# A change to a kernel

A Trainium2 kernel in raw Bass. Each change is traced through the code before it is run; then its result is given, and at the end why.

## The inputs

From the reference program:

~~~python
kernel_name = 'mk_conv_seq_d1_conv_nhwc512_0f6552'
_drawn_inputs = setup_inputs
def setup_inputs(seed: int = 0):
    np.random.seed(seed)
    _w = jnp.asarray
    def _rec_inputs():
        import jax
        import jax.numpy as jnp
        _gk = jax.random.key(seed)
        x = -0.0001748 + 1 * jax.random.normal(jax.random.fold_in(_gk, 1), (16, 30, 30, 512), jnp.float32)
        return x
    x = _rec_inputs()
    def _L0_conv_setup():
        import jax, jax.numpy as jnp
        import numpy as np
        D_MODEL = 512
        NUM_HEADS = 8
        BIAS_SIZE = 2 * 30 - 1
        LN_EPS = 1e-05
        def _spatial_bias_matrix(spatial_bias, H, W):
            idx = jnp.arange(H * W)
            hh, ww = (idx // W, idx % W)
            dist = jnp.abs(hh[:, None] - hh[None, :]) + jnp.abs(ww[:, None] - ww[None, :])
            return spatial_bias[:, 0][dist]
        key = jax.random.key(seed)
        ks = jax.random.split(key, 12)
        d = D_MODEL
        s = 1.0 / np.sqrt(d)
        inp = {'x': jax.random.normal(ks[0], (16, 30, 30, d), dtype=jnp.float32), 'wq': jax.random.normal(ks[1], (d, d), dtype=jnp.float32) * s, 'bq': jnp.zeros((d,), jnp.float32), 'wk': jax.random.normal(ks[2], (d, d), dtype=jnp.float32) * s, 'bk': jnp.zeros((d,), jnp.float32), 'wv': jax.random.normal(ks[3], (d, d), dtype=jnp.float32) * s, 'bv': jnp.zeros((d,), jnp.float32), 'wo': jax.random.normal(ks[4], (d, d), dtype=jnp.float32) * s, 'bo': jnp.zeros((d,), jnp.float32), 'ln_gamma': jnp.ones((d,), jnp.float32), 'ln_beta': jnp.zeros((d,), jnp.float32), 'spatial_bias': jax.random.normal(ks[5], (BIAS_SIZE, BIAS_SIZE), dtype=jnp.float32) * 0.02}
        return inp
    _L0_conv_all = _L0_conv_setup()
    _L0_conv_in = {k: v for k, v in _L0_conv_all.items() if k in ('wq', 'bq', 'wk', 'bk', 'wv', 'bv', 'wo', 'bo', 'ln_gamma', 'ln_beta', 'spatial_bias', )}
    del _L0_conv_all
    return {
        "x": x,
        "L0_conv_wq": _L0_conv_in["wq"],
        "L0_conv_bq": _L0_conv_in["bq"],
        "L0_conv_wk": _L0_conv_in["wk"],
        "L0_conv_bk": _L0_conv_in["bk"],
        "L0_conv_wv": _L0_conv_in["wv"],
        "L0_conv_bv": _L0_conv_in["bv"],
        "L0_conv_wo": _L0_conv_in["wo"],
        "L0_conv_bo": _L0_conv_in["bo"],
        "L0_conv_ln_gamma": _L0_conv_in["ln_gamma"],
        "L0_conv_ln_beta": _L0_conv_in["ln_beta"],
        "L0_conv_spatial_bias": _L0_conv_in["spatial_bias"],
    }
def setup_inputs(seed=0):
    import zlib
    import numpy as np
    out = dict(_drawn_inputs(seed))
    spreads = {'L0_conv_bq': (0.0, 0.8),
     'L0_conv_bk': (0.0, 2.0),
     'L0_conv_bv': (0.0, 0.1),
     'L0_conv_bo': (0.0, 0.1),
     'L0_conv_ln_gamma': (1.0, 0.2),
     'L0_conv_ln_beta': (0.0, 0.1)}
    factors = {'L0_conv_spatial_bias': 39.002}
    for name, (base, spread) in spreads.items():
        noise = np.random.default_rng([zlib.crc32(name.encode()), seed]).standard_normal(out[name].shape)
        drawn = base * np.exp(spread * noise) if base else spread * noise
        out[name] = jnp.asarray(drawn.astype(out[name].dtype))
    for name, factor in factors.items():
        out[name] = (out[name] * factor).astype(out[name].dtype)
    return out
~~~

## The kernel

This version passes the check below. Parts that the changes do not touch are left out, as marked.

~~~python
from contextlib import ExitStack
import concourse.bass as bass
from concourse import mybir
F32 = mybir.dt.float32
F32R = mybir.dt.float32r
ALU = mybir.AluOpType
ACT = mybir.ActivationFunctionType
B, GRID, D, HEADS = 16, 30, 512, 8
S = GRID * GRID
DK = D // HEADS
ROWS = 4
TT = ROWS * GRID
NT = -(-S // TT)
SP_ = NT * TT
LAST = S - (NT - 1) * TT
# ... lines 16 to 28 stand in the diff
TERMS = [(0, 0), (0, 1), (1, 0)]
QUERY, KEY = 0, 1
AHEAD = 3
EXP_AHEAD = 2
NORM_AHEAD = 1
BUFS = 4
PIECES = [(KEY, 0), (KEY, 1), (QUERY, 0), (QUERY, 1)]
# ... lines 36 to 45 left out
    return out
PLAN = [
    piece_steps(1, {6: 2, 7: 2, 8: 4, 10: 4, 11: 4}),
    piece_steps(2, {1: 2, 2: 1, 3: 1, 5: 2, 6: 1, 7: 1, 8: 2, 9: 2, 10: 2, 11: 2}),
    piece_steps(3, {1: 2, 2: 1, 3: 1, 5: 2, 6: 1, 7: 1, 8: 2, 9: 2, 10: 2, 11: 2}),
# ... lines 51 to 57 stand in the diff
    work = []
    p, v = divmod(u, PER_PAIR)
    if p == PAIRS - 1 and last and v > PER_GROUP and v % PER_GROUP in (1, 2):
        work += [("final", 2 * (v // PER_GROUP) - 2 + v % PER_GROUP - 1)]
    if p == 0:
        if v < NT // 2:
            work += [("value", 2 * v), ("value", 2 * v + 1)]
        if v % PER_GROUP == 1 and not first:
            work += [("out", v // 2), ("out", v // 2 + 1)]
    if not (p == PAIRS - 1 and last):
        work += PLAN[p].get(v, [])
    if u in XT_UNITS and not last:
        work += [("xt", XT_UNITS.index(u))]
    return work
PROLOGUE = [("first_xt", t) for t in range(NT)] + [("steps", 0, j, 0, KT) for j in range(len(PIECES))]
def bank_of(use):
    if use[0] == "xt":
        return 0
    if use[0] == "piece":
        return PIECE_BANKS[use[1]][use[2]]
    return use[1] % 2
def uses_of(works, bank=None):
# ... lines 80 to 85 left out
    return [w for w in uses if bank is None or bank_of(w) == bank]
def works_of(units, first=False, last=False):
    return [w for u in units for w in background(u, first, last)]
def his_of(uses):
    return sum(2 if w[0] == "piece" else 1 if w[0] in ("xt", "first_xt") else 0 for w in uses)
def counts(bank):
    lots = [uses_of(PROLOGUE, bank), uses_of(works_of(range(UNITS), first=True), bank),
# ... lines 93 to 95 left out
class Image:
    xt = "xt"
    def __init__(self, b, first=False, last=False):
        self.b, self.first, self.last = b, first, last
    def start(self, bank, what):
        before, in_first, in_middle = COUNTS[bank][what]
# ... lines 102 to 104 left out
    def use(self, use):
        bank = bank_of(use)
        return self.start(bank, 0) + self.uses(bank).index(use)
    def hi(self, use):
        bank = bank_of(use)
        uses = self.uses(bank)
        return self.start(bank, 1) + his_of(uses[:uses.index(use)])
    def uses_before_unit(self, u, bank):
        return self.start(bank, 0) + len(uses_of(works_of(range(u), self.first, self.last), bank))
    def unit(self, u):
        return self.b * UNITS + u
class Prologue:
    b, first, last = -1, True, False
    xt = "first_xt"
    def use(self, use):
        return uses_of(PROLOGUE, bank_of(use)).index(use)
    def hi(self, use):
        uses = uses_of(PROLOGUE, bank_of(use))
        return his_of(uses[:uses.index(use)])
def images(eng, body):
    body(Image(0, first=True))
    with eng.Fori(1, B - 1) as b:
        body(Image(b))
    body(Image(B - 1, last=True))
def attention_layernorm(nc, x, wq, bq, wk, bk, wv, bv, wo, bo, gamma, beta, spatial_bias, out):
    x_t = x.rearrange("b h w d -> b (h w) d")
    out_t = out.rearrange("b h w d -> b (h w) d")
    with ExitStack() as ctx:
        def sb(name, shape, dt=F32):
            return ctx.enter_context(nc.sbuf_tensor(name, shape, dt))
        def sem(name):
            return ctx.enter_context(nc.semaphore(name))
        def dram(name, shape, dt):
            return nc.dram_tensor(name, shape, dt, kind="Internal").ap()
        wqk_split = dram("wqk_split", [PAIRS, 128, 2, 2, KT, 128], F32)
        bias_grid = dram("bias_grid", [BIAS + 2, BIAS], F32)
        bias_by_w = dram("bias_by_w", [GRID, BIAS + 2, GRID], F32)
        wqk_sb = sb("wqk_sb", [128, 2, KT, 128], F32R)
        wv_sb = sb("wv_sb", [128, 2, KT, D], F32R)
        wo_sb = sb("wo_sb", [128, 2, KT, D], F32R)
        window = sb("window", [TT, WIN, GRID])
# ... lines 146 to 155 stand in the diff
        x_nat = y = tokens
        bv_all = sb("bv_all", [TT, D])
        bo_all = sb("bo_all", [TT, D])
        gamma_all = sb("gamma_all", [TT, D])
        beta_all = sb("beta_all", [TT, D])
# ... lines 161 to 177 stand in the diff
        wq_split = ctx_t[:, :, :, 0:D]
        s_ps = ctx.enter_context(nc.psum_tensor("s_ps", [128, 2, 2, 512], F32))
        t_ps = ctx.enter_context(nc.psum_tensor("t_ps", [128, 2, 512], F32))
        pv_ps = ctx.enter_context(nc.psum_tensor("pv_ps", [128, 512], F32))
        spare_ps = ctx.enter_context(nc.psum_tensor("spare_ps", [128, 512], F32))
# ... lines 183 to 196 left out
        window_in = sem("window_in")
        cleared = sem("cleared")
        ident_zero = sem("ident_zero")
        ident_ok = sem("ident_ok")
        scores_full = sem("scores_full")
        scores_min = sem("scores_min")
        exp_done = sem("exp_done")
        inv_done = sem("inv_done")
# ... lines 205 to 207 left out
        t0_moved = sem("t0_moved")
        t1_moved = sem("t1_moved")
        pv_full = sem("pv_full")
        ctx_hi = sem("ctx_hi")
        ctx_lo = sem("ctx_lo")
        bank_full = [sem("spare_full"), sem("side_full")]
        bank_hi = [sem("spare_hi"), sem("side_hi")]
        bank_free = [sem("spare_free"), sem("side_free")]
# ... lines 216 to 224 left out
        mean_done = sem("mean_done")
        eps_done = sem("eps_done")
# ... lines 227 to 232 left out
        def rows(t):
            return LAST if t == NT - 1 else TT
        banks = [spare_ps, pv_ps]
        def halves(ap):
            return ap.rearrange("p (a c) -> p a c", a=2)
# ... lines 238 to 244 stand in the diff
            cols = slice(PIECES[j][1] * HALF, PIECES[j][1] * HALF + HALF)
            for head in range(2):
                a, c = DK * head, DK * (1 - head)
                eng.dma_start(k_sb[c:c + DK, p % 2, head, :, cols].bitcast(F32),
                              k_sb[a:a + DK, p % 2, head, :, cols].bitcast(F32)).then_inc(k_copied, 16)
        def y_of(t, final):
            return last_tokens[0:rows(t), t, :] if final else y[0:rows(t), t % 2, :]
        @block.sync
        def _(sp):
            sp.dma_start(raw[0], wk.rearrange("(t p) n -> p t n", p=128)).then_inc(wk_raw, 16)
            sp.dma_start(line_raw[:, :], spatial_bias[:, 0:1].rearrange("a b -> b a"),
                         allow_slow_non_contiguous=True).then_inc(line_in, 16)
            for t in range(NT):
                sp.dma_start(first_x(t)[0:rows(t), :], x_t[0, t * TT:t * TT + rows(t), :]).then_inc(first_x_in[t], 16)
            sp.dma_start(raw[1], wq.rearrange("(t p) n -> p t n", p=128)).then_inc(wq_raw, 16)
            for dst, src in ((bk_col, bk), (bq_col, bq)):
                sp.dma_start(dst[:, :], src.rearrange("(t p) -> p t", p=128), allow_slow_non_contiguous=True
                             ).then_inc(columns_in, 16)
            sp.wait_ge(grid_made, 5)
            sp.dma_start(bias_grid, grid).then_inc(grid_kept, 16)
            for kind, src, kept, split in ((KEY, wk_split, wk_kept, 2), (QUERY, wq_split, wq_kept, 3)):
                sp.wait_ge(w_lo, split)
                for part in range(2):
                    for p in range(PAIRS):
                        sp.dma_start(wqk_split[p, :, kind, part, :, :],
                                     src[:, part, :, 128 * p:128 * p + 128].bitcast(F32)
                                     ).then_inc(kept, 16)
            for r, w in zip(raw, (wv, wo)):
                sp.dma_start(r, w.rearrange("(t p) n -> p t n", p=128)).then_inc(wvo_raw, 16)
            sp.wait_ge(grid_kept, 16)
            windows = bass.AP(tensor=bias_grid.tensor, offset=bias_grid.offset + GRID - 1,
                              ap=[[BIAS, BIAS + 2], [-1, GRID], [1, GRID]])
# ... lines 277 to 285 stand in the diff
            def load_x(b, t):
                sp.dma_start(x_nat[0:rows(t), t % 2, :], x_t[b, t * TT:t * TT + rows(t), :]).then_inc(x_in[t % 2], 16)
            def load_residual(b, t):
                sp.dma_start(y[0:rows(t), t % 2, :], x_t[b, t * TT:t * TT + rows(t), :]
                             ).then_inc(res_in[t % 2], 16)
# ... lines 291 to 293 left out
            def store(b, g):
                for t in (2 * g, 2 * g + 1):
                    sp.wait_ge(shifted, NT * b + t + 1)
                    sp.dma_start(out_t[b, t * TT:t * TT + rows(t), :], tokens[0:rows(t), t % 2, :]
                                 ).then_inc(stored[t % 2], 16)
                if g + 1 < NT // 2:
                    for i in range(2):
                        sp.wait_ge(stored[i], 16 * (NT // 2 * b + g + 1))
                        load_residual(b, 2 * g + 2 + i)
            def store_final(t):
                sp.wait_ge(shifted, NT * (B - 1) + t + 1)
                sp.dma_start(out_t[B - 1, t * TT:t * TT + rows(t), :], y_of(t, True)).then_inc(stored[t % 2], 16)
            def body(im):
                for u in range(UNITS):
                    if im.last and u == (PAIRS - 1) * PER_PAIR:
                        use = ("piece", PAIRS - 1, len(PIECES) - 1)
                        sp.wait_ge(bank_full[bank_of(use)], im.use(use) + 1)
                        for t in range(NT):
                            sp.dma_start(y_of(t, True), x_t[B - 1, t * TT:t * TT + rows(t), :]
                                         ).then_inc(res_in[t % 2], 16)
                    for work in background(u - 3, im.first, im.last) if u > 3 else []:
                        if work[0] == "final":
# ... lines 316 to 322 stand in the diff
                            copy_keys(sp, im, work[1], work[2])
                    if not im.last:
                        if u == XT_UNITS[0] - 8:
                            for t in range(2):
                                if im.first:
                                    sp.wait_ge(bank_full[t], COUNTS[t][0][0])
                                else:
                                    sp.wait_ge(stored[t], 16 * (NT // 2) * im.b)
                                    sp.nop(nofuse=True)
                                load_x(im.b + 1, t)
                        t = u - XT_UNITS[0] - 1
                        if 0 <= t < NT - 2:
                            sp.wait_ge(bank_full[0], im.use(("xt", t)) + 1)
                            load_x(im.b + 1, t + 2)
                        if t == NT - 1:
                            sp.wait_ge(bank_full[0], im.use(("xt", t)) + 1)
                            sp.nop(nofuse=True)
            images(sp, body)
            for u in range(UNITS - 3, UNITS + 1):
                for work in background(u, False, True):
                    if work[0] == "final":
                        store_final(work[1])
            for i in range(2):
                sp.wait_ge(stored[i], 16 * (NT // 2) * B)
        @block.tensor
        def _(pe):
            def xt_tile(im, t):
                bank, n = bank_of((im.xt, t)), im.use((im.xt, t))
                if not isinstance(n, int) or n:
                    pe.wait_ge(bank_free[bank], n)
                if isinstance(im, Prologue):
# ... lines 354 to 358 left out
                n_rows = rows(t) if isinstance(im, Prologue) else TT
                for k in range(KT):
                    last = pe.transpose(banks[bank][:, k * TT:k * TT + n_rows], tile[0:n_rows, 128 * k:128 * k + 128],
                                        ident[0:n_rows, 0:n_rows])
                last.then_inc(bank_full[bank], 1)
            def bank_wait(im, u, use):
                bank, n = bank_of(use), im.use(use)
# ... lines 366 to 377 stand in the diff
                for k in range(k0, k1):
                    for i, (a, c) in enumerate(TERMS):
                        last = pe.matmul(banks[bank][:, 0:HALF], wqk_sb[:, a, k, :],
                                         xt[:, c, k, half * HALF:half * HALF + HALF],
                                         start=(k == 0 and i == 0), stop=(k == KT - 1 and i == PARTS - 1))
                if k1 == KT:
                    last.then_inc(bank_full[bank], 1)
            def value_tile(im, u, t):
                bank_wait(im, u, ("value", t))
                if t == 0 and im.first:
                    pe.wait_ge(w_lo, 5)
                for k in range(KT):
                    for i, (a, c) in enumerate(TERMS):
                        last = pe.matmul(banks[t % 2][0:TT, :], xt[:, a, k, t * TT:t * TT + TT], wv_sb[:, c, k, :],
                                         start=(k == 0 and i == 0), stop=(k == KT - 1 and i == PARTS - 1))
                last.then_inc(bank_full[t % 2], 1)
            def out_tile(im, u, work):
                t = work[1]
                bank_wait(im, u, work)
                if work == ("out", 0):
                    pe.wait_ge(ctx_lo, GROUPS * im.b)
                if work[0] == "final" and t % 2 == 0:
                    pe.wait_ge(ctx_lo, GROUPS * (B - 1) + (PAIRS - 1) * NT // 2 + t // 2 + 1)
                for k in range(PAIRS):
                    for i, (a, c) in enumerate(TERMS):
                        last = pe.matmul(banks[t % 2][0:TT, :], ctx_t[:, a, k, t * TT:t * TT + TT], wo_sb[:, c, k, :],
                                         start=(k == 0 and i == 0), stop=(k == PAIRS - 1 and i == PARTS - 1))
                last.then_inc(bank_full[t % 2], 1)
            def scores(im, u, pieces_of):
                p, v = divmod(u % UNITS, PER_PAIR)
                t, head = divmod(v, 2)
                unit = im.unit(u)
                if v == 0:
                    for j in (2, 3):
                        use = ("piece", p, j)
                        pe.wait_ge(bank_free[bank_of(use)], pieces_of.use(use) + 1)
                    pair = PAIRS * im.b + u // PER_PAIR
# ... lines 415 to 442 stand in the diff
                if not isinstance(group, int) or group:
                    pe.wait_ge(ctx_lo, group)
                p = g // (NT // 2)
                n = GW if (g + 1) % (NT // 2) else GW - (TT - LAST)
                for k in range(NT):
                    for head in range(2):
                        f = (2 * p + head) * DK
                        last = pe.matmul(pv_ps[DK * head:DK * head + DK, 0:n], values[0:TT, k, f:f + DK],
                                         prob_t[:, head, k, 0:n], start=(k == 0), stop=(k == NT - 1),
                                         skip_group_check=True)
                last.then_inc(pv_full, 1)
            pe.wait_ge(ident_ok, 1)
            pro = Prologue()
            for work in PROLOGUE:
                if work[0] == "first_xt":
# ... lines 458 to 475 stand in the diff
                        elif work[0] == "steps":
                            steps(im, u, *work[1:])
                        elif work[0] == "value":
                            value_tile(im, u, work[1])
# ... lines 480 to 482 left out
            end = Image(B - 1, last=True)
            context(end, GROUPS - 1, end.uses_before_unit(UNITS, 1))
            for work in background(UNITS, False, True):
                out_tile(end, UNITS, work)
        @block.scalar
        def _(act):
            def weight_hi(dst, src, scale=1.0):
                nc.scalar.activation(dst, src, ACT.Copy, scale=scale).then_inc(w_hi, 1)
# ... lines 491 to 495 left out
            def xt_hi(im, t):
                m, bank = rows(t), bank_of((im.xt, t))
                act.wait_ge(bank_full[bank], im.use((im.xt, t)) + 1)
                nc.scalar.activation(xt[:, 0, :, t * TT:t * TT + m],
                                     banks[bank][:, 0:KT * TT].rearrange("p (k t) -> p k t", k=KT)[:, :, 0:m],
                                     ACT.Copy).then_inc(bank_hi[bank], 1)
            def piece_hi(im, p, j):
                kind, half = PIECES[j]
                cols = slice(half * HALF, half * HALF + HALF)
                bank = bank_of(("piece", p, j))
                act.wait_ge(bank_full[bank], im.use(("piece", p, j)) + 1)
                for head in range(2):
                    a = DK * head
                    dst = q_sb[a:a + DK, p % 2, head, cols] if kind == QUERY else k_sb[a:a + DK, p % 2, head, 0, cols]
                    bias = (bq_col if kind == QUERY else bk_col)[a:a + DK, p:p + 1]
                    nc.scalar.activation(dst, banks[bank][a:a + DK, 0:HALF], ACT.Identity, bias=bias
                                         ).then_inc(bank_hi[bank], 1)
                if half and not (im.last and p == PAIRS - 1 and kind == QUERY):
                    load_wqk(im, *((p, QUERY) if kind == KEY else ((p + 1) % PAIRS, KEY)))
# ... lines 515 to 535 stand in the diff
                nc.scalar.activation(ctx_t[:, 0, p, c:c + n], pv_ps[:, 0:n], ACT.Copy).then_inc(ctx_hi, 1)
            def load_wqk(im, p, kind):
                split = wqk_split[p, :, kind]
                if isinstance(im, Prologue) and kind == QUERY:
                    split = wq_split[:, :, :, 0:128].bitcast(F32)
# ... lines 541 to 544 left out
            act.wait_ge(wk_kept, 16 * 2 * PAIRS)
# ... lines 546 to 553 left out
            act.wait_ge(bq_scaled, 1)
            for j in range(2, 4):
                act.wait_ge(wq_kept, 16 * 2 * PAIRS)
                piece_hi(pro, 0, j)
            for u in range(EXP_AHEAD):
# ... lines 559 to 566 stand in the diff
                    for work in background(u, im.first, im.last):
                        if work[0] == "xt":
                            xt_hi(im, work[1])
                    if not (im.last and u + EXP_AHEAD >= UNITS):
                        exponentials(im, u + EXP_AHEAD)
                    for work in background(u, im.first, im.last):
# ... lines 573 to 575 left out
            context_hi(Image(B - 1, last=True), GROUPS - 1)
        @block.vector
        def _(dve):
            dve.wait_ge(line_in, 16)
            nc.vector.memset(grid[:, 0:2 * BIAS], 0.0).then_inc(grid_made, 1)
            pitch = grid.ap[0][0]
            centre = (GRID + 1) * BIAS + GRID - 1
# ... lines 583 to 595 stand in the diff
            weight_lo(1, wqk_sb[:, 1, :, :], wqk_sb[:, 0, :, :], raw[0][:, :, 0:128], 1.0)
            dve.wait_ge(w_lo, 1)
            dve.nop(nofuse=True).then_inc(wqk_in, 16)
            weight_lo(2, wk_split[:, 1], wk_split[:, 0], raw[0], 1.0)
            weight_lo(3, wq_split[:, 1], wq_split[:, 0], raw[1], -float(DK) ** -0.5)
# ... lines 601 to 603 left out
            def xt_lo(im, t):
                m, bank = rows(t), bank_of((im.xt, t))
                dve.wait_ge(bank_hi[bank], im.hi((im.xt, t)) + 1)
                nc.vector.tensor_tensor(xt[:, 1, :, t * TT:t * TT + m],
                                        banks[bank][:, 0:KT * TT].rearrange("p (k t) -> p k t", k=KT)[:, :, 0:m],
                                        xt[:, 0, :, t * TT:t * TT + m].bitcast(F32), ALU.subtract
                                        ).then_inc(bank_free[bank], 1)
            def piece_lo(im, p, j):
                kind, half = PIECES[j]
                cols = slice(half * HALF, half * HALF + HALF)
                for head in range(2):
                    a, c = DK * head, DK * (1 - head)
                    bank = bank_of(("piece", p, j))
                    dve.wait_ge(bank_hi[bank], im.hi(("piece", p, j)) + head + 1)
                    if kind == QUERY:
                        hi, lo = q_sb[a:a + DK, p % 2, head, cols], q_sb[c:c + DK, p % 2, head, cols]
                    else:
                        hi, lo = k_sb[a:a + DK, p % 2, head, 0, cols], k_sb[a:a + DK, p % 2, head, 1, cols]
                    bias = (bq_col if kind == QUERY else bk_col)[a:a + DK, p:p + 1]
                    nc.vector.scalar_tensor_tensor(out=lo, in0=banks[bank][a:a + DK, 0:HALF], scalar=bias,
                                                   in1=hi.bitcast(F32), op0=ALU.add, op1=ALU.subtract
                                                   ).then_inc(bank_free[bank] if head else lo_a, 1)
# ... lines 626 to 632 stand in the diff
            def biased_scores(im, u):
                unit = im.unit(u)
                t = u % PER_PAIR // 2
                dve.wait_ge(scores_full, unit + 1)
# ... lines 637 to 655 stand in the diff
                dve.wait_ge(ctx_hi, GROUPS * im.b + g + 1)
                nc.vector.tensor_tensor(ctx_t[:, 1, p, c:c + n], pv_ps[:, 0:n],
                                        ctx_t[:, 0, p, c:c + n].bitcast(F32), ALU.subtract).then_inc(ctx_lo, 1)
            def out_sum(im, work):
                t, final = work[1], work[0] == "final"
                y = y_of(t, final)
                i, m, n = t % 2, rows(t), NT * (im.b if final else im.b - 1) + t + 1
                use = im.use(work)
                dve.wait_ge(bank_full[i], use + 1)
                dve.wait_ge(res_bias, n)
                nc.vector.tensor_tensor(y, banks[i][0:m, :], y, ALU.add).then_inc(bank_free[i], 1)
                dve.wait_ge(bank_free[i], use + 1)
# ... lines 668 to 671 left out
            def out_norm(b, t, final=False):
                i, m, n = t % 2, rows(t), NT * b + t + 1
                y = y_of(t, final)
                dve.wait_ge(rstd_done, n)
                nc.vector.tensor_scalar(y, y, mean_var[0:m, i, 0:1], rstd[0:m, i:i + 1],
                                        ALU.subtract, ALU.mult).then_inc(normed, 1)
# ... lines 678 to 680 left out
            nc.vector.memset(prob[:, :, S:SP_], 0.0).then_inc(cleared, 1)
            for j in range(2):
                piece_lo(pro, 0, j)
            weight_lo(4, wv_sb[:, 1, :, :], wv_sb[:, 0, :, :], raw[0], 1.0)
            weight_lo(5, wo_sb[:, 1, :, :], wo_sb[:, 0, :, :], raw[1], 1.0)
            dve.wait_ge(w_lo, 5)
            nc.vector.memset(values[:, NT - 1, :], 0.0).then_inc(cleared, 1)
# ... lines 688 to 695 stand in the diff
                invert_sum(Image(0, first=True), u)
# ... lines 697 to 710 stand in the diff
                    for work in works:
                        if work[0] == "xt":
                            xt_lo(im, work[1])
                    for work in works:
                        if work[0] == "steps" and work[4] == KT:
# ... lines 716 to 718 left out
                        elif work[0] in ("out", "final"):
                            out_sum(im, work)
                    for work in background(u - 1, im.first, im.last) if u else []:
                        if work[0] == "final":
                            out_norm(B - 1, work[1], final=True)
                    if not im.first and u % PER_GROUP == 2 and u < PER_PAIR:
                        for t in (u // 2 - 1, u // 2):
                            out_norm(im.b - 1, t)
            images(dve, body)
            context_lo(Image(B - 1, last=True), GROUPS - 1)
            for work in background(UNITS, False, True):
                out_sum(Image(B - 1, last=True), work)
            for work in background(UNITS, False, True):
                out_norm(B - 1, work[1], final=True)
# ... lines 733 to 740 stand in the diff
            pool.wait_ge(small_in, 16 * 4)
            def add_bias(t, final=False):
                y = y_of(t, final)
                nc.gpsimd.tensor_tensor(y, y, bo_all[0:rows(t), :], ALU.add).then_inc(res_bias, 1)
            def reciprocal_std(b, t):
                i, m, n = t % 2, rows(t), NT * b + t + 1
                pool.wait_ge(mean_done, n)
                nc.gpsimd.tensor_tensor(var_eps[0:m, i:i + 1], mean_var[0:m, i, 1:2], eps_col[0:m, :], ALU.add
                                        ).then_inc(eps_done, 1)
                pool.wait_ge(eps_done, n)
                nc.gpsimd.tensor_tensor(rstd[0:m, i:i + 1], var_eps[0:m, i:i + 1], minus_half[0:m, :], ALU.pow
                                        ).then_inc(rstd_done, 1)
            def scale_shift(b, t, final=False):
                m, n, y = rows(t), NT * b + t + 1, y_of(t, final)
# ... lines 755 to 757 left out
                nc.gpsimd.tensor_tensor(y, y, beta_all[0:m, :], ALU.add).then_inc(shifted, 1)
            with pool.Fori(0, B - 1) as b:
# ... lines 760 to 768 left out
            for i in range(2):
                pool.wait_ge(res_in[i], 16 * (NT // 2) * B)
            for t in range(NT):
                add_bias(t, final=True)
# ... lines 773 to 780 left out
class Before:
    def __init__(self, im):
        self.b = im.b - 1
# ... lines 784 to 800 left out
~~~

## The check

Each version is built for the chip and then run in the instruction-level simulator with its race detector on. The run must end, and the outputs must be finite and agree with the reference within bounds. A version can fail by a data race, a semaphore race, a deadlock, NaN or inf, wrong values, a read of memory that it has not written, or a refusal by the build. The simulator fills memory that was never written with NaN and refuses most reads of bytes that still belong to an earlier tile.

## Change 1, to the kernel above

~~~diff
--- before.py
+++ after.py
@@ -16,13 +16,16 @@
 HALF = S // 2
 KT = D // 128
 PAIRS = HEADS // 2
-UNITS = PAIRS * NT * 2
-PER_PAIR = NT * 2
+PER_PAIR = NT * 2 - 1
+UNITS = PAIRS * PER_PAIR
 GROUPS = PAIRS * NT // 2
 PER_GROUP = 4
+TAIL = PER_PAIR - 1
+HEAD_ROWS = 64
+TAIL_ROWS = HEAD_ROWS + LAST
 GW = 2 * TT
 BIAS = 2 * GRID - 1
-WIN = 2 * NT * ROWS - ROWS - 2
+WIN = 2 * (NT - 1) * ROWS - 2
 EPS = 1e-5
 BIG = 3.0e38
 PARTS = 3
@@ -51,7 +54,15 @@
     piece_steps(0, {1: 2, 2: 2, 5: 2, 6: 1, 7: 1, 8: 2, 9: 2, 10: 2, 11: 2}),
 ]
 PIECE_BANKS = [(1, 0, 1, 0), (0, 1, 1, 0), (0, 0, 1, 0), (0, 0, 1, 0)]
-XT_UNITS = list(range(3 * PER_PAIR - 4, 3 * PER_PAIR + 4))
+XT_UNITS = list(range(3 * PER_PAIR - 3, 3 * PER_PAIR + 5))
+def group_of(u):
+    return u // PER_PAIR * (NT // 2) + u % PER_PAIR // PER_GROUP
+def ends_group(u):
+    return u % PER_PAIR % PER_GROUP == 0
+def units_of_groups(g):
+    return g // (NT // 2) * PER_PAIR + g % (NT // 2) * PER_GROUP
+def unit_rows(u):
+    return TAIL_ROWS if u % PER_PAIR == TAIL else TT
 def background(u, first, last):
     if u == UNITS:
         return [("final", NT - 2), ("final", NT - 1)] if last else []
@@ -146,10 +157,11 @@
         with nc.sbuf_tensor("last_tokens", [TT, NT, D], F32) as last_tokens:
             pass
         xt = sb("xt", [128, 2, KT, SP_], F32R)
+        tail_window = sb("tail_window", [128, GRID, GRID])
         values = sb("values", [128, NT, D])
         q_sb = sb("q_sb", [128, 2, 2, SP_], F32R)
         k_sb = sb("k_sb", [128, 2, 2, 2, S], F32R)
-        prob = sb("prob", [TT, BUFS, SP_])
+        prob = sb("prob", [TAIL_ROWS, BUFS, SP_])
         prob_t = sb("prob_t", [TT, 2, NT, GW])
         ctx_t = sb("ctx_t", [128, 2, PAIRS, SP_], F32R)
         tokens = sb("tokens", [TT, 2, D])
@@ -161,17 +173,17 @@
         bq_col = sb("bq_col", [128, PAIRS])
         bk_col = sb("bk_col", [128, PAIRS])
         ident = sb("ident", [128, 128])
-        row_min = sb("row_min", [TT, 4])
-        row_sum = sb("row_sum", [TT, 4])
-        row_inv = sb("row_inv", [TT, 4])
+        row_min = sb("row_min", [TAIL_ROWS, 4])
+        row_sum = sb("row_sum", [TAIL_ROWS, 4])
+        row_inv = sb("row_inv", [TAIL_ROWS, 4])
         stats = sb("stats", [TT, 2, 6])
         mean_var = sb("mean_var", [TT, 2, 2])
         var_eps = sb("var_eps", [TT, 2])
         rstd = sb("rstd", [TT, 2])
-        minus_half = sb("minus_half", [TT, 1])
-        eps_col = sb("eps_col", [TT, 1])
-        line_raw = sb("line_raw", [1, BIAS])
-        grid = prob_t[0:1, :, :, :].rearrange("p h a b -> p (h a b)")[:, 0:(BIAS + 2) * BIAS]
+        constants = sb("constants", [TT, 2])
+        minus_half, eps_col = constants[:, 0:1], constants[:, 1:2]
+        flat = prob_t[0:1, :, :, :].rearrange("p h a b -> p (h a b)")
+        grid, line_raw = flat[:, 0:(BIAS + 2) * BIAS], flat[:, (BIAS + 2) * BIAS:(BIAS + 3) * BIAS]
         raw = [values[:, 0:KT, :], values[:, KT:2 * KT, :]]
         wk_split = k_sb[:, :, :, :, :].rearrange("p b h q s -> p (b h q s)")[:, 0:2 * KT * D].rearrange(
             "p (a k n) -> p a k n", a=2, k=KT)
@@ -238,7 +250,7 @@
         def first_x(t):
             if t < 2:
                 return x_nat[:, t, :]
-            return prob[:, :, :].rearrange("p b s -> p (b s)")[:, (t - 2) * D:(t - 1) * D]
+            return prob[0:TT, :, :].rearrange("p b s -> p (b s)")[:, (t - 2) * D:(t - 1) * D]
         def copy_keys(eng, im, p, j):
             use = ("piece", p, j)
             eng.wait_ge(bank_free[bank_of(use)], im.use(use) + 1)
@@ -277,9 +289,15 @@
             sp.dma_start(bias_by_w.rearrange("w h v -> h w v"), windows, allow_slow_non_contiguous=True).then_inc(by_w_kept, 16)
             sp.wait_ge(by_w_kept, 16)
             for hh in range(ROWS):
-                r0 = ROWS - 1 - hh
+                r0 = 2 * ROWS - 1 - hh
                 sp.dma_start(window[hh * GRID:(hh + 1) * GRID, :, :], bias_by_w[:, r0:r0 + WIN, :]
                              ).then_inc(window_in, 16)
+            sp.wait_ge(cleared, 1)
+            for head in range(2):
+                for hh in range(LAST // GRID):
+                    row, r0 = HEAD_ROWS * head + GRID * hh, ROWS - 1 - hh
+                    sp.dma_start(tail_window[row:row + GRID, :, :], bias_by_w[:, r0:r0 + GRID, :]
+                                 ).then_inc(window_in, 16)
             for dst, src in ((bv_all, bv), (bo_all, bo), (gamma_all, gamma), (beta_all, beta)):
                 sp.dma_start(dst[:, :], src.rearrange("(a d) -> a d", a=1).broadcast_to([TT, D])
                              ).then_inc(small_in, 16)
@@ -316,7 +334,7 @@
                             store_final(work[1])
                     if u == 0 and not im.first:
                         residuals(im.b - 1, 0)
-                    if not im.first and u % PER_GROUP == 3 and u < PER_PAIR:
+                    if not im.first and u % PER_GROUP == 3 and u <= PER_PAIR:
                         store(im.b - 1, u // PER_GROUP)
                     for work in background(u - 1, im.first, im.last) if u else []:
                         if work[0] == "steps" and work[4] == KT and PIECES[work[2]][0] == KEY:
@@ -366,12 +384,16 @@
                 if not isinstance(n, int) or n:
                     pe.wait_ge(bank_free[bank], n)
                 if bank == 1 and u is not None and not (im.first and u < PER_GROUP):
-                    pe.wait_ge(ctx_lo, GROUPS * im.b + u // PER_GROUP)
+                    pe.wait_ge(ctx_lo, GROUPS * im.b + group_of(u))
             def steps(im, u, p, j, k0, k1):
                 kind, half = PIECES[j]
                 bank = bank_of(("piece", p, j))
                 if k0 == 0:
                     bank_wait(im, u, ("piece", p, j))
+                    if p == 0:
+                        for t in range(NT // 2 * half + 2, NT // 2 * half + 4):
+                            use = (im.xt, t)
+                            pe.wait_ge(bank_free[bank_of(use)], im.use(use) + 1)
                     if half == 0:
                         pe.wait_ge(wqk_in, 32 * (PAIRS * (im.b + 1 if p == 0 else im.b) + p)
                                    + (16 if kind == KEY else 32))
@@ -415,28 +437,32 @@
                     pe.wait_ge(k_copied, 64 * (pair + 1))
                 if not isinstance(unit, int) or unit >= 2:
                     pe.wait_ge(scores_min, unit - 1)
+                blocks = [(head, t * TT, TT)] if v < TAIL else [(1, t * TT - HEAD_ROWS, TAIL_ROWS), (0, t * TT, HEAD_ROWS)]
                 for half in range(2):
-                    for part in range(2):
-                        last = pe.matmul(s_ps[0:TT, u % 2, half, 0:HALF],
-                                         q_sb[:, p % 2, head, t * TT:t * TT + TT],
-                                         k_sb[:, p % 2, head, part, half * HALF:half * HALF + HALF],
-                                         start=(part == 0), stop=(part == 1))
+                    for head, q0, n in blocks:
+                        for part in range(2):
+                            last = pe.matmul(s_ps[0:n, u % 2, half, 0:HALF],
+                                             q_sb[:, p % 2, head, q0:q0 + n],
+                                             k_sb[:, p % 2, head, part, half * HALF:half * HALF + HALF],
+                                             start=(part == 0), stop=(part == 1), skip_group_check=v == TAIL)
                 last.then_inc(scores_full, 1)
             def transposes(im, u):
                 unit = im.unit(u)
                 pe.wait_ge(prob_done, unit + 1)
+                n = unit_rows(u)
                 for k in range(NT):
                     if k % 4 == 0 and (not isinstance(unit, int) or unit):
                         pe.wait_ge((t0_moved, t1_moved)[k // 4], unit)
-                    last = pe.transpose(t_ps[0:TT, k // 4, k % 4 * TT:k % 4 * TT + TT],
-                                        prob[:, u % BUFS, k * TT:k * TT + TT], ident[0:TT, 0:TT])
+                    last = pe.transpose(t_ps[0:TT, k // 4, k % 4 * 128:k % 4 * 128 + n],
+                                        prob[0:n, u % BUFS, k * TT:k * TT + TT], ident[0:n, 0:n])
                     if k == 3:
                         last.then_inc(t0_full, 1)
                 last.then_inc(t1_full, 1)
             def context(im, g, side_uses):
                 group = GROUPS * im.b + g
-                pe.wait_ge(t0_moved, PER_GROUP * (group + 1))
-                pe.wait_ge(t1_moved, PER_GROUP * (group + 1))
+                units = UNITS * im.b + units_of_groups(g + 1)
+                pe.wait_ge(t0_moved, units)
+                pe.wait_ge(t1_moved, units)
                 pe.wait_ge(bank_free[1], side_uses)
                 if g == 0:
                     pe.wait_ge(bank_free[0], im.use(("value", NT - 2)) + 1)
@@ -458,18 +484,18 @@
                     xt_tile(pro, work[1])
                 else:
                     steps(pro, None, *work[1:])
-            pe.wait_ge(cleared, 5)
+            pe.wait_ge(cleared, 6)
             for u in range(AHEAD):
                 scores(Image(0, first=True), u, pro)
             def body(im):
                 for u in range(UNITS):
-                    if u % PER_GROUP == 0 and u:
-                        context(im, u // PER_GROUP - 1, im.uses_before_unit(u, 1))
+                    if not (im.last and u + AHEAD >= UNITS):
+                        scores(im, u + AHEAD, im)
+                    if ends_group(u) and u:
+                        context(im, group_of(u) - 1, im.uses_before_unit(u, 1))
                     if u == 0 and not im.first:
                         context(Before(im), GROUPS - 1, im.uses_before_unit(0, 1))
                     transposes(im, u)
-                    if not (im.last and u + AHEAD >= UNITS):
-                        scores(im, u + AHEAD, im)
                     for work in background(u, im.first, im.last):
                         if work[0] == "xt":
                             xt_tile(im, work[1])
@@ -515,21 +541,25 @@
             def exponentials(im, u):
                 unit = im.unit(u)
                 act.wait_ge(scores_min, unit + 1)
-                s = u % 4
-                nc.scalar.activation(prob[:, u % BUFS, 0:S], prob[:, u % BUFS, 0:S], ACT.Exp, scale=-1.0,
-                                     bias=row_min[:, s:s + 1], accum_out=row_sum[:, s:s + 1]).then_inc(exp_done, 1)
+                s, n = u % 4, unit_rows(u)
+                nc.scalar.activation(prob[0:n, u % BUFS, 0:S], prob[0:n, u % BUFS, 0:S], ACT.Exp, scale=-1.0,
+                                     bias=row_min[0:n, s:s + 1], accum_out=row_sum[0:n, s:s + 1]).then_inc(exp_done, 1)
             def move_transposes(im, u):
                 t, head = divmod(u % PER_PAIR, 2)
                 unit = im.unit(u)
-                c, m = t % 2 * TT, rows(t)
+                c = t % 2 * TT
                 for half, (full, moved) in enumerate(((t0_full, t0_moved), (t1_full, t1_moved))):
                     act.wait_ge(full, unit + 1)
-                    group = GROUPS * im.b + u // PER_GROUP
-                    if half == 0 and u % PER_GROUP == 0 and (not isinstance(group, int) or group):
+                    group = GROUPS * im.b + group_of(u)
+                    if half == 0 and ends_group(u) and (not isinstance(group, int) or group):
                         act.wait_ge(pv_full, group)
-                    nc.scalar.activation(prob_t[:, head, 4 * half:4 * half + 4, c:c + m],
-                                         t_ps[0:TT, half, 0:4 * TT].rearrange("p (k t) -> p k t", k=4)[:, :, 0:m],
-                                         ACT.Copy).then_inc(moved, 1)
+                    if t < NT - 1:
+                        dst = prob_t[:, head, 4 * half:4 * half + 4, c:c + TT]
+                        src = t_ps[0:TT, half, :].rearrange("p (k t) -> p k t", k=4)[:, :, 0:TT]
+                    else:
+                        dst = prob_t[:, :, 4 * half:4 * half + 4, c:c + LAST]
+                        src = t_ps[0:TT, half, :].rearrange("p (k h t) -> p h k t", k=4, h=2)[:, :, :, 0:LAST]
+                    nc.scalar.activation(dst, src, ACT.Copy).then_inc(moved, 1)
             def context_hi(im, g):
                 p, c, n = group_columns(g)
                 act.wait_ge(pv_full, GROUPS * im.b + g + 1)
@@ -559,8 +589,8 @@
                 exponentials(Image(0, first=True), u)
             def body(im):
                 for u in range(UNITS):
-                    if u % PER_GROUP == 0 and u:
-                        context_hi(im, u // PER_GROUP - 1)
+                    if ends_group(u) and u:
+                        context_hi(im, group_of(u) - 1)
                     if u == 0 and not im.first:
                         context_hi(Before(im), GROUPS - 1)
                     move_transposes(im, u)
@@ -583,13 +613,14 @@
             for n, (sh, sw) in enumerate(((1, 1), (1, -1), (-1, 1), (-1, -1))):
                 quadrant = bass.AP(tensor=grid.tensor, offset=grid.offset + centre,
                                    ap=[[pitch, 1], [sh * BIAS, GRID], [sw, GRID]])
-                by_distance = bass.AP(tensor=line_raw[:, :].tensor, offset=0, ap=[[BIAS, 1], [1, GRID], [1, GRID]])
+                by_distance = bass.AP(tensor=line_raw.tensor, offset=line_raw.offset, ap=[[pitch, 1], [1, GRID], [1, GRID]])
                 dve.wait_ge(grid_made, n + 1)
                 nc.vector.tensor_scalar(quadrant, by_distance, -1.0, None, ALU.mult).then_inc(grid_made, 1)
             def weight_lo(n, dst, hi, src, scale):
                 dve.wait_ge(w_hi, n)
                 nc.vector.scalar_tensor_tensor(out=dst, in0=src, scalar=scale, in1=hi.bitcast(F32), op0=ALU.mult,
                                                op1=ALU.subtract).then_inc(w_lo, 1)
+            nc.vector.memset(tail_window[:, :, :], 0.0).then_inc(cleared, 1)
             nc.vector.memset(q_sb[:, :, :, S:SP_].bitcast(F32), 0.0).then_inc(cleared, 1)
             nc.vector.memset(xt[:, :, :, S:SP_].bitcast(F32), 0.0).then_inc(cleared, 1)
             nc.vector.memset(ctx_t[:, :, :, S:SP_].bitcast(F32), 0.0).then_inc(cleared, 1)
@@ -626,7 +657,7 @@
             def value_move(im, t):
                 dve.wait_ge(bank_full[t % 2], im.use(("value", t)) + 1)
                 if t == 0 and im.first:
-                    dve.wait_ge(cleared, 5)
+                    dve.wait_ge(cleared, 6)
                 m = rows(t)
                 nc.vector.tensor_tensor(values[0:m, t, :], banks[t % 2][0:m, :], bv_all[0:m, :],
                                         ALU.add).then_inc(bank_free[t % 2], 1)
@@ -637,19 +668,20 @@
                 if not isinstance(unit, int) or unit >= BUFS:
                     dve.wait_ge(t1_full, unit + 1 - BUFS)
                 dve.nop(nofuse=True)
-                w0 = WIN - GRID - ROWS * t
+                n, w0 = unit_rows(u), WIN - GRID - ROWS * t
+                bias = window[:, w0:w0 + GRID, :] if t < NT - 1 else tail_window[0:n, :, :]
                 nc.vector.tensor_tensor_reduce(
-                    halves(prob[:, u % BUFS, 0:S]), s_ps[0:TT, u % 2, :, 0:HALF],
-                    halves(window[:, w0:w0 + GRID, :].rearrange("p a c -> p (a c)")),
-                    1.0, BIG, ALU.add, ALU.min, row_min[:, u % 4:u % 4 + 1]).then_inc(scores_min, 1)
+                    halves(prob[0:n, u % BUFS, 0:S]), s_ps[0:n, u % 2, :, 0:HALF],
+                    halves(bias.rearrange("p a c -> p (a c)")),
+                    1.0, BIG, ALU.add, ALU.min, row_min[0:n, u % 4:u % 4 + 1]).then_inc(scores_min, 1)
             def invert_sum(im, u):
-                s = u % 4
+                s, n = u % 4, unit_rows(u)
                 dve.wait_ge(exp_done, im.unit(u) + 1)
-                nc.vector.reciprocal(row_inv[:, s:s + 1], row_sum[:, s:s + 1]).then_inc(inv_done, 1)
+                nc.vector.reciprocal(row_inv[0:n, s:s + 1], row_sum[0:n, s:s + 1]).then_inc(inv_done, 1)
             def normalise(im, u):
-                s = u % 4
+                s, n = u % 4, unit_rows(u)
                 dve.wait_ge(inv_done, im.unit(u) + 1)
-                nc.vector.tensor_scalar(prob[:, u % BUFS, 0:S], prob[:, u % BUFS, 0:S], row_inv[:, s:s + 1], None,
+                nc.vector.tensor_scalar(prob[0:n, u % BUFS, 0:S], prob[0:n, u % BUFS, 0:S], row_inv[0:n, s:s + 1], None,
                                         ALU.mult).then_inc(prob_done, 1)
             def context_lo(im, g):
                 p, c, n = group_columns(g)
@@ -688,8 +720,8 @@
             dve.wait_ge(small_in, 16 * 4)
             for j in range(2, 4):
                 piece_lo(pro, 0, j)
-            dve.wait_ge(window_in, 16 * ROWS)
-            dve.wait_ge(cleared, 5)
+            dve.wait_ge(window_in, 16 * (ROWS + 2 * LAST // GRID))
+            dve.wait_ge(cleared, 6)
             for u in range(AHEAD):
                 biased_scores(Image(0, first=True), u)
             for u in range(NORM_AHEAD):
@@ -697,14 +729,14 @@
                 normalise(Image(0, first=True), u)
             def body(im):
                 for u in range(UNITS):
-                    if u % PER_GROUP == 0 and u:
-                        context_lo(im, u // PER_GROUP - 1)
-                    if u == 0 and not im.first:
-                        context_lo(Before(im), GROUPS - 1)
                     if not (im.last and u + NORM_AHEAD >= UNITS):
                         invert_sum(im, u + NORM_AHEAD)
                     if not (im.last and u + NORM_AHEAD >= UNITS):
                         normalise(im, u + NORM_AHEAD)
+                    if ends_group(u) and u:
+                        context_lo(im, group_of(u) - 1)
+                    if u == 0 and not im.first:
+                        context_lo(Before(im), GROUPS - 1)
                     if not (im.last and u + AHEAD >= UNITS):
                         biased_scores(im, u + AHEAD)
                     works = background(u, im.first, im.last)
@@ -733,8 +765,8 @@
         @block.gpsimd
         def _(pool):
             nc.gpsimd.memset(ident[:, :], 0.0).then_inc(ident_zero, 1)
-            nc.gpsimd.memset(minus_half[:, :], -0.5).then_inc(ident_zero, 1)
-            nc.gpsimd.memset(eps_col[:, :], EPS).then_inc(ident_zero, 1)
+            nc.gpsimd.memset(minus_half, -0.5).then_inc(ident_zero, 1)
+            nc.gpsimd.memset(eps_col, EPS).then_inc(ident_zero, 1)
             pool.wait_ge(ident_zero, 3)
             nc.gpsimd.affine_select(out=ident[:, :], in_=ident[:, :], compare_op=ALU.not_equal, fill=1.0, base=0,
                                     pattern=[[-1, 128]], channel_multiplier=1).then_inc(ident_ok, 1)
~~~

### Trace

1. Hunks in order.
- Constants: `PER_PAIR` 16→15, `UNITS` 64→60, `TAIL` 14, `HEAD_ROWS` 64, `TAIL_ROWS` 124, `WIN` 58→54.
- `XT_UNITS` becomes 42..49; group helpers are added.
- SBUF: `tail_window` is added; `prob` and `row_*` get 124 rows; `constants` merges two columns; `line_raw` moves into `prob_t`.
- `first_x` slices `prob[0:TT]`.
- SP: new `r0`, four tail DMAs behind `cleared`, and `u <= PER_PAIR` for stores.
- PE: `group_of` in `bank_wait`, xt waits in `steps`, two-block scores, 128-column transposes in `t_ps`, context counts, scores moved first.
- ACT: row counts, a tail move, group tests.
- DVE: `line_raw` pattern, a sixth `cleared` memset, row counts, `context_lo` moved later.
- Pool: memsets on the `constants` columns.

2. Space per partition, in bytes. `wqk_sb` 4096, `wv_sb` and `wo_sb` 32768, `window` 6480, `xt` 30720, `tail_window` 3600, `values` 16384, `q_sb` 15360, `k_sb` 28800, `prob` 15360, `prob_t` 15360, `ctx_t` 30720, `tokens` 4096, four broadcast rows 8192, `ident` 512: 212448. This must be checked item by item: 4096+32768=36864, 43344, 74064, 77664, 94048, 109408, 138208, 153568, 168928, 199648, 203744, 211936, 212448. Small columns: 32+48+48+16+8+8+8=168. The total is 212616, or 212832 if each tensor takes a multiple of 32. The Trainium skill (SBUF) leaves about 208 KiB, 212992. It fits on that padding; this is narrow.

3. Do the aliases hold? `last_tokens` needs 8·512·4=16384 bytes at the address of `xt`, which is 30720 long, so `tail_window` behind it is untouched. `flat` has 3840 elements; `grid` takes 0..3598 and `line_raw` 3599..3657. `by_distance` reads i+j up to 58 from `line_raw.offset`. Its writer is the DMA with `line_in`, for which DVE waits. The first `prob_t` write is in `move_transposes`, long after the window chain. Closed.

4. Window values. Old index: (3-hh)+(28-4t)=31-hh-4t. New: `r0`=7-hh, `w0`=24-4t, the same sum. The largest slice is 7+54=61=`BIAS + 2`, inside. At t=6, `w0`=0. For t=7 the tail needs 3-hh, which is `r0 = ROWS - 1 - hh`. Tail rows land at 0, 30, 64, 94, ending at 124. Rows 60..63 come from the memset.

5. Can that memset race the tail DMAs? `nc.vector.memset(tail_window...)` is the first DVE instruction to increment `cleared`, and SP waits `cleared >= 1`. The Trainium skill (PSUM, on queues) calls VectorE's queue strict FIFO, and every printed increment of `cleared` is DVE's, so value 1 belongs to this memset. DVE needs only `line_in`, `grid_made` before it: no cycle. The consumer waits `window_in >= 16*(4+4)`=128, eight DMAs. `cleared` totals six: tail, q, xt, ctx, prob, values; the waits say 6. A wait on it in a left-out line cannot be checked.

6. Tail scores, v=14, t=7. Block one: head 1, columns 776..899, rows 0..123; rows 64..123 hold queries 840..899. Block two: head 0, columns 840..903, rows 0..63. Does the second start damage the first block? The Trainium skill (PSUM) says the first matmul clears bits of the bank over the written quadrants, here partitions 0..63 only, and not data. Rows 64..123 had already taken both parts. Rows 0..63 are overwritten, then accumulated. Columns 900..903 of `q_sb` are the zeroed pad, so rows 60..63 score 0, bias 0, exp 1, sum 900: finite.

7. Bank and slot parity: `UNITS`=60 divides by 2 and 4, so `u % 2`, `u % BUFS` and `u % 4` continue across images. For unit 62 the scores wait `scores_min >= unit-1` still frees bank 0.

8. Transposes. Last column start 3·128, width 124, end 508 ≤ 512. Input `prob[0:124]`, pad columns cleared by `prob[:, :, S:SP_]` over 124 rows, other columns written by the tail's reduce. The move reads h=0: 0..59 and h=1: 64..123 of each 128; columns 124..127, possibly unwritten, are never read. The destination `prob_t[:, :, 4*half:..., 120:180]` is partition plus three free dims, which matches the 4-D operand form. The last context uses n=180. Good for both heads.

9. Groups: unit boundaries 0,4,8,12 in each pair. `units_of_groups(g + 1)`: g=2→12, g=3→15, g=15→60. At u=15 PE waits `t0_moved >= 15`, met by ACT at step 14. `move_transposes` at u=12 waits `pv_full >= 3`, i.e. groups 0..2 are finished before `prob_t` is overwritten. At u=60, `group_of`=16, met by the final `context_lo`.

10. Work placement. Outputs at v=1,5,9,13 cover tiles 0..7; norms at 2,6,10,14 (14<15); stores at 3,7,11,15 through `<=`. Finals at v=5,6,9,10,13,14 give 0..5, and unit 60 gives 6,7; SP's tail range 57..60 stores 4..7. `PLAN` keys end at 11, below 15.

11. Does reordering deadlock? At v=12 PE's `scores` waits for the query pieces, the last of them from background v=11, freed at the end of DVE step 11. That DVE step needs `biased_scores(14)`, issued by PE at its step 11 start, and ACT's `piece_hi` at step 11, after `exponentials(13)` on a `scores_min` from DVE step 10. No dependence on PE step 12. `normalise(u+1)` before `context_lo` needs an exponential of ACT step u-1. Bank-1 work at a boundary waits `ctx_lo` of the same step, fed by context before it. Acyclic.

12. xt timing. Pair 3's pieces end at u=41; tiles are transposed at 42..49. KEY half 0 starts at u=46 and needs tiles 0..3 (columns 0..449); the added waits cover 2 and 3, with earlier ones on the same banks. Half 1 starts at u=50 and waits 6,7, freed by DVE step 49. In the prologue tiles alternate over two banks, and the two waits cover one of each. Bank 0 has no piece between 42 and 49: KEY half 0 uses bank 1. x loads at 34 and 43..48 fit, and the last wait is at 50.

13. Row scalars: `row_min`, `row_sum`, `row_inv` have 124 rows, written before each read by the same n. `prob` reuse still waits `t1_full >= unit+1-BUFS`. `ctx_t` for group 3 of pair 0 is rewritten from u=15, after output tiles 6,7 at u=13 on the in-order PE.

14. No fault was found. The riskiest new access is the tail's overlapping score write, closed by block order and the quadrant-wise clear. The remaining doubts are the narrow SBUF total and left-out lines. The forecast is a pass.

Verdict before the run: it passes the check (chance of passing: 80 in 100).

### Result

The version failed with a data race.

~~~text
RaceCondition: Single-core race (core 0)
WRITE(mean_var) without proper synchronization with prior op READ(mean_var) which is Pool instruction #651, but this WRITE is only synchronized with Pool instructions through #650.
Prior Instruction I-10427 :  PL TensorTensor wait:S[mean_done]>=126 out=[dt.float32@var_eps_set+1:[[2, 120], [1, 1]]] in=[dt.float32@mean_var_set+3:[[4, 120], [1, 1]], dt.float32@constants_set+1:[[2, 120], [1, 1]]] op=AluOpType.add  update:S[eps_done]++1
Current Instruction I-10242 : DVE BNStatsAggregate out=[dt.float32@mean_var_set+2:[[4, 60], [1, 2]]] in=[dt.float32@stats_set+6:[[12, 60], [1, 6]]]  update:S[mean_done]++1
~~~

## Trying a fix

`mean_var_set+3` in the Pool read is slot 1's variance; `mean_done>=126` is `NT * b + t + 1` with b=15, t=5. The DVE write `mean_var_set+2` over 60 rows is slot 1 for tile 7. Between them `out_norm` of tile 5 should wait for `rstd_done` 126, hence for that read. The last image issues `("final", 5)` at v=14, formerly unit 62, now 59. DVE norms a final only at the next unit, from `background(u - 1, ...)`. `UNITS` = 60 removed that unit, and the code after `images(dve, body)` norms only tiles 6 and 7. Tile 5 is never normalised. The shorter `PER_PAIR` set this off. The missing norm must run before `out_sum` of tile 7. SP's closing range already covers unit 59; key copies end at v=12, so neither needs mending.

~~~diff
--- before.py
+++ after.py
@@ -758,4 +758,7 @@
                             out_norm(im.b - 1, t)
             images(dve, body)
+            for work in background(UNITS - 1, False, True):
+                if work[0] == "final":
+                    out_norm(B - 1, work[1], final=True)
             context_lo(Image(B - 1, last=True), GROUPS - 1)
             for work in background(UNITS, False, True):
~~~

`background(59, False, True)` holds only `("final", 5)`, so one norm is added. It waits for `rstd_done` 126, which orders Pool's variance read before tile 7's aggregate, and supplies the missing `normed` increment. Its order between the sum of tile 5 and those of tiles 6 and 7 is that of the passing kernel, so no wait cycle is expected. The run had reached the last tile; wrong values or a slip in the left-out Pool tail remain the risk. Chance of passing: 89 in 100.

The patched version passed the check.

The run confirms that the race is gone and the outputs agree; the patched version was not run on a chip. The patch cures the fault: tile 5 is normalised again, and its wait comes with it. It gives up no part of the change, and the printed code shows no other place to mend. "key copies end at v=12" gives only a bound: `PLAN` keys stop at 11, and the last key step rests on left-out lines.

## Why change 1 failed

A later write to a reused slot must be ordered after the earlier read on the other engine. For `mean_var`, between tiles 5 and 7 of the last image, the wait that gives this order comes only with the norm. With 64 units, one trip remained after tile 5's final and ran it.

A chip would be harmed: by the code, tile 5 never has its mean subtracted or its rstd applied, and its `normed` increment never comes. Whether Pool then also stalls is not run.

The trace in hindsight. Step 10 went wrong. It listed "Finals at v=5,6,9,10,13,14" and checked SP's tail range, then treated the finals as handled; "norms at 2,6,10,14" covers only the norms of earlier images. It assumed that every final unit still had a following trip on DVE, and did not hold the delayed loop over `background(u - 1, im.first, im.last)` and the closing loop over `background(UNITS, False, True)` against the new last unit.

Step 13 closed the `row_*` scalars, but no step followed `mean_var`, whose slot reuse by tiles 5 and 7 depends on that norm. Step 14's "No fault was found" falls with step 10.

To carry over. When a change shortens an unrolled schedule, list for each consumer delayed by one or more trips which items fall due after the last trip, and check that its epilogue takes them on every engine. A dropped call also drops its waits, so check the slot that those waits guarded.
